# A change to a kernel

A Trainium2 kernel in raw Bass. Each change is traced through the code before it is run; then its result is given, and at the end why.

## The inputs

From the reference program:

~~~python
kernel_name = 'mk_vit_tower_cls_d1_tok_img4096_r4_da1356'
~~~

The reference program's inputs, by name, type and shape:

~~~text
x: float32 [64, 128, 64, 2]
cls_tok: float32 [1, 1, 1024]
L0_tok_log_dt: float32 [128]
L0_tok_B: float32 [128, 64, 2]
L0_tok_inv_A_real: float32 [128, 64]
L0_tok_A_imag: float32 [128, 64]
L0_attn_Lambda_ri: float32 [64, 2]
L0_attn_p_ri: float32 [64, 2]
L0_attn_q_ri: float32 [64, 2]
L0_attn_Vc_ri: float32 [64, 64, 2]
L0_attn_Ct_ri: float32 [1, 64, 2]
L0_attn_Bp: float32 [64, 1]
L0_attn_D: float32 [1]
L0_attn_log_step: float32 [1]
L0_ffn_W_base: float32 [1024, 1024]
L0_ffn_b_base: float32 [1024]
L0_ffn_W_router: float32 [8, 1024]
L0_ffn_b_router: float32 [8]
L0_ffn_lora_A: float32 [8, 1024, 16]
L0_ffn_lora_B: float32 [8, 16, 1024]
~~~

## The kernel

This version passes the check below. Parts that the changes do not touch are left out, as marked.

~~~python
from contextlib import ExitStack
import numpy as np
import concourse.bass as bass
from concourse import mybir
F32 = mybir.dt.float32
F32R = mybir.dt.float32r
I32 = mybir.dt.int32
U16 = mybir.dt.uint16
ALU = mybir.AluOpType
ACT = mybir.ActivationFunctionType
AX = mybir.AxisListType
P = 128
C = 64
H = 128
N = 64
L = 1024
NB = L // P
E = 8
RK = 16
ER = E * RK
AR = ER + E
WA = AR + L
CUTS = (0, 386, 774, WA)
NC = len(CUTS) - 1
TH = P // C
TILES = H // TH
NE, NF = 8, 16
PW = NB + NE + NF
EPS = 1e-5
MAGIC = 12582912.0
MAGIC13 = 1536.0
TWO_PI = float(np.float32(6.2831850))
INV_2PI = 0.15915494309189535
PI_PARTS = (6.28125, 0.0019350051879882812, 3.0198490e-07)
# ... lines 35 to 41 left out
def shape_tables():
    f = np.float32
    ident = np.eye(P, dtype=f)
    power = np.concatenate([128 * np.arange(NB), 16 * np.arange(NE), np.arange(NF)])
    phase = np.zeros((P, PW))
    phase[0::2, 0:NB + NE] = 0.25
    powers = np.concatenate([np.broadcast_to(power, (P, PW)), phase], 1).astype(f)
    half = np.pi * np.arange(L) / L
    half = np.stack([np.cos(half), np.sin(half)]).astype(f)
    ps = 2 * np.pi * np.outer(np.arange(P), np.arange(P)) / P
    r, s, q = np.arange(NB), np.arange(P), np.arange(NB)
    ang = 2 * np.pi * q[None, None, :] * (128 * r[None, :, None] + s[:, None, None]) / L
    twiddle = np.concatenate([np.cos(ang), -np.sin(ang)], 2) / L
    k = np.arange(1, E + 1)
    mean_of_top = np.tril(np.ones((E, E))) / k[:, None]
    sparse = np.concatenate([mean_of_top.ravel(), -1.0 / k])
    return {
        "k_ident": np.concatenate([ident, ident[::-1], np.cos(ps), np.sin(ps)], 1).astype(f),
        "k_powers": powers,
        "k_half": half,
        "k_twiddle": twiddle.reshape(P, NB * 2 * NB).astype(f),
        "k_sparse": np.broadcast_to(sparse, (P, E * E + E)).astype(f).copy(),
    }
def raw(t, offset, dims):
    return bass.AP(tensor=t.tensor, offset=offset, ap=[list(d) for d in dims])
def build(nc, a, out, dbg=None):
    with ExitStack() as ctx:
        def sb(name, shape, dt=F32):
            return ctx.enter_context(nc.sbuf_tensor(name, shape, dt))
        def sem(name):
            return ctx.enter_context(nc.semaphore(name))
        def psum(name, n):
            return ctx.enter_context(nc.psum_tensor(name, [P, n], F32))
        ident4 = sb("ident4", [P, 4 * P])
        ident, exch = ident4[:, 0:P], ident4[:, P:2 * P]
# ... lines 77 to 87 left out
        planes_t = sb("planes_t", [P, 7, P])
        size = sb("size", [P, H, PW])
        powers = sb("powers", [P, 2 * PW])
        x_in = sb("x_in", [C, 2, TH, P])
        x_swap = sb("x_swap", [C, 2, TH, P])
        turn_f, turn_l, turn_k = (sb(n, [P, TH, PW]) for n in ("turn_f", "turn_l", "turn_k"))
        angle, wave = sb("angle", [P, 2, TH, PW]), sb("wave", [P, 2, TH, PW])
        power = sb("power", [P, 2, 2, TH, PW])
# ... lines 96 to 99 left out
        q_hi, q_lo = sb("q_hi", [P, TH, P], F32R), sb("q_lo", [P, TH, P], F32R)
        h1_t = sb("h1_t", [P, NB, P])
        h1_hi, h1_lo = sb("h1_hi", [P, NB, P], F32R), sb("h1_lo", [P, NB, P], F32R)
        h1, h2 = sb("h1", [P, L]), sb("h2", [P, L])
        h2_halves, h2_turned = sb("h2_halves", [P, 2, L], U16), sb("h2_turned", [P, 2 * NB, P], U16)
        h2_t = sb("h2_t", [P, NB, P])
        h2_hi = sb("h2_hi", [P, 2, NB, P], F32R)
        h2_lo = sb("h2_lo", [P, 2, NB, P], F32R)
        h2_bias = sb("h2_bias", [P, 2, L])
# ... lines 109 to 122 left out
        kpad = nc.dram_tensor("kpad", [1, P + L], F32, kind="Internal").ap()
        p_x = psum("p_x", 512)
        p_a = psum("p_a", 1024)
        p_b = psum("p_b", 1024)
        p_f = psum("p_f", NC * 512)
        names = ("ld_exp ld_a ld_r ld_const ld_ssm ld_s4 ld_s4b ld_w0 ld_w1 ld_ar ld_misc ld_x0 ld_x1 k_out k_back stored0 stored1 "
                 "v_chain g_chain p_chain v_step g_step consts_g "
                 "exp_done em1_done coeff s4_d s4_sq s4_v s4_sum s4_at s4_b s4_k s4_kt s4_ktc t_rev t_hi_s t_split cum_mm cum_done "
                 "ssm_r ssm_s a_abs planes planes_t planes_c size_e size_done lb_hi_s lb_done "
                 "w_mean w_cent w_tr w_hi_s w_lo_s r_tr r_evac ar_mean ar_cent ar_done "
                 "angles waves turn_low power_done x_sw x_t g_prod g_done g_hi_s g_split q_done q_hi_s q_split "
                 "h1T h1_t h1hi h1lo h1row h1_sb mvar1 rs1 y_mm h2_s h2cut h2go h2turn h2_t h2hi h2lo mvar2 rs2 h2b "
                 "ar_mm base0 gated hwT hw_split u_done u_hi_s u_split t_sum_s0 t_sum_s t_sum_hi_s t_sum_done ld_bias o_mm fin").split()
        S = {n: sem(n) for n in names}
        block = ctx.enter_context(nc.Block())
        def chain(eng, name):
            count = [0]
            def link(ins):
                count[0] += 1
                ins.then_inc(S[name], 1)
                eng.wait_ge(S[name], count[0])
            return link
        SMALL = 48
# ... lines 146 to 148 left out
        def sm(n, w=N):
            return small[:, n, 0:w]
        LH = L // 2
# ... lines 152 to 161 left out
        u_hi, u_lo = t_hi[:, 6 * P:8 * P], t_lo[:, 6 * P:8 * P]
        cls_row = h2[0:1, :]
        router_rows = h1_t[0:E, :, :].rearrange("p k c -> p (k c)")
        k_rows = hw[0:NB, :]
        x_rows = a["x"].rearrange("c h n r -> c h (n r)")
        def heads(t):
            return bass.ds(TH * (t - 1), TH)
        def flat(t):
            return t[:, :, :, :].rearrange("p h a c -> p (h a c)")
        def flat_t(t):
            return t[:, :, :].rearrange("p k c -> p (k c)")
        def halves_of(words):
            return words.bitcast(U16).rearrange("p (l r) -> p r l", r=2)
        by_head_psum = p_a[:, :].rearrange("p (h a c) -> p h a c", h=TH, a=NB)
        def by_head(t):
            return t[:, :, :].rearrange("p a (h c) -> p h a c", h=TH)
        def bcast(ap, axis, count):
            shape = list(ap.shape)
            shape.insert(axis, count)
            return ap.unsqueeze(axis).broadcast_to(shape)
        def steps(eng, step):
            for t in range(3):
                step(t, t % 2, (t - 1) // 2)
            with eng.Fori(1, TILES // 2 - 1) as i:
                step(2 * i + 1, 1, i)
                step(2 * i + 2, 0, i)
            for t in range(TILES - 1, TILES + 2):
                step(t, t % 2, (t - 1) // 2)
        def step_chain(eng, name):
            count = [0]
            def own(ins):
                count[0] += 1
                ins.then_inc(S[name], 1)
            def start():
                count[0] = 0
                eng.sem_clear(S[name])
            own.start, own.wait = start, lambda: eng.wait_ge(S[name], count[0])
            return own
        mul, add, sub = ALU.mult, ALU.add, ALU.subtract
# ... lines 201 to 208 left out
            def tt(o, x, y, op):
                link(eng.tensor_tensor(o, x, y, op))
# ... lines 211 to 231 left out
        def _(sp):
            def load(dst, src, s):
                sp.dma_start(dst, src).then_inc(S[s], 16)
# ... lines 235 to 254 left out
            def load_w(i):
                sp.wait_ge(S["w_cent"], i - 1)
                load(res[:, i % 2, :], a["L0_ffn_W_base"][i * P:(i + 1) * P, :], f"ld_w{i % 2}")
            load_w(2)
            load_w(3)
            for k in range(NB):
                load(ar_raw[:, k, 0:ER].rearrange("p (e r) -> p e r", e=E),
                     raw(a["L0_ffn_lora_A"], k * P * RK, [[RK, P], [L * RK, E], [1, RK]]), "ld_ar")
            for t in (1, 2):
                load(x_in[:, t % 2, :, :], x_rows[:, TH * (t - 1):TH * t, :], f"ld_x{t % 2}")
            sp.wait_ge(S["s4_sum"], 1)
            load(lora_b, a["L0_ffn_lora_B"].rearrange("e r o -> (e r) o"), "ld_misc")
            load(cls_row, a["cls_tok"].rearrange("a b l -> (a b) l"), "ld_misc")
            sp.wait_ge(S["p_chain"], 2)
            sp.dma_start(raw(kpad, 0, [[P, 1], [1, P]]), zero_row[:, :]).then_inc(S["k_out"], 16)
            load_w(4)
            sp.wait_ge(S["s4_ktc"], 1)
            sp.dma_start(raw(kpad, P, [[P, NB], [1, P]]), k_rows).then_inc(S["k_out"], 16)
            load_w(5)
            sp.wait_ge(S["k_out"], 32)
            sp.wait_ge(S["r_tr"], 1)
            sp.dma_start(t_rev, raw(kpad, 1, [[1, P], [1, L]])).then_inc(S["k_back"], 16)
            load_w(6)
            load_w(7)
            sp.wait_ge(S["ar_done"], 2)
            load(bias, raw(a["L0_ffn_b_base"], 0, [[0, P], [1, L]]), "ld_bias")
            load(b_router, raw(a["L0_ffn_b_router"], 0, [[0, P], [1, E]]), "ld_bias")
            load(sparse, a["k_sparse"], "ld_bias")
            def load_x(t, par):
                load(x_in[:, par, :, :], x_rows[:, bass.ds(TH * (t - 1), TH), :], f"ld_x{par}")
            def store(t, par):
                for k in range(TH):
                    dst = out[:, bass.ds(TH * t + k - 1, 1), :].rearrange("c a l -> c (a l)")
                    sp.dma_start(dst, res[k * C:(k + 1) * C, par, :]).then_inc(S[f"stored{par}"], 16)
            def turn_h2(t):
                sp.wait_ge(S["h2cut"], t + 1)
                sp.sem_inc(S["h2go"], 1)
                sp.dma_start_transpose(h2_turned[:, :, :], h2_halves[:, :, :].rearrange("p r l -> p (r l)"))\
                    .then_inc(S["h2turn"], 16)
            turn_h2(0)
            sp.wait_ge(S["x_t"], 1)
            load_x(3, 1)
            turn_h2(1)
            sp.wait_ge(S["fin"], NC)
            sp.dma_start(out[:, 0:1, :].rearrange("c a l -> c (a l)"), res[0:C, 0, :]).then_inc(S["stored0"], 16)
            def turn(t, par, more):
                if more:
                    sp.wait_ge(S["x_t"], t + 1)
                    load_x(t + 3, 1 - par)
                if not (isinstance(t, int) and t == TILES):
                    turn_h2(t + 1)
                sp.wait_ge(S["fin"], NC * t + NC)
                store(t, par)
            with sp.Fori(0, TILES // 2 - 2) as i:
                turn(2 * i + 1, 1, True)
                turn(2 * i + 2, 0, True)
            for t in range(TILES - 3, TILES + 1):
                turn(t, t % 2, t + 3 <= TILES)
            sp.wait_ge(S["stored0"], 16 + 32 * (TILES // 2))
            sp.wait_ge(S["stored1"], 32 * (TILES // 2))
        def three(pe, o, x_hi, x_lo, y_hi, y_lo, start, stop):
            pe.matmul(o, x_hi, y_hi, start=start, stop=False)
            pe.matmul(o, x_hi, y_lo, start=False, stop=False)
            return pe.matmul(o, x_lo, y_hi, start=False, stop=stop)
# ... lines 319 to 327 left out
        def triangle(pe, bank, start, stop):
            hi = 4 * bank + 4
            for j in range(4 * bank, hi - 1):
                three(pe, p_a[:, j * P:hi * P], h1_hi[:, j, :], h1_lo[:, j, :], t_hi[:, 0:(hi - j) * P], t_lo[:, 0:(hi - j) * P],
                      start and j == 4 * bank, False)
            return pe.matmul(p_a[:, (hi - 1) * P:hi * P], h1_t[:, hi - 1, :], t_first[:, :], start=False, stop=stop)
        def product(c):
            return slice(512 * c, 512 * c + CUTS[c + 1] - CUTS[c]), slice(CUTS[c], CUTS[c + 1])
# ... lines 336 to 338 left out
        def _(pe):
# ... lines 340 to 394 left out
            for h in range(TH):
                for k in range(NB):
                    last = pe.matmul(pa[:, h, k, :], cls_row[:, k * P:(k + 1) * P], ones[0:1, 0:C], start=True, stop=True)
            last.then_inc(S["h1T"], 1)
            turn_w(7)
            pe.wait_ge(S["w_lo_s"], NB)
# ... lines 401 to 403 left out
            def step(t, par, turn):
                n = t if isinstance(t, int) else None
                cur, feed, nxt = n is None or n <= TILES, n is None or n >= 1, n is None or n < TILES
                prv = 1 - par
                if nxt:
                    pe.wait_ge(S["x_sw"], t + 1)
                    if feed:
                        pe.wait_ge(S["g_prod"], t)
                if cur:
                    pe.wait_ge(S["h1hi"], t + 1)
                    pe.wait_ge(S["h1lo"], t + 1)
                    if feed:
                        pe.wait_ge(S["h1_sb"], t)
                    for k in range(NB):
                        last = pe.transpose(p_b[:, k * P:(k + 1) * P], h1_t[:, k, :], ident)
                    last.then_inc(S["h1row"], 1)
                if nxt:
                    for h in range(TH):
                        pe.transpose(p_x[:, h * C:(h + 1) * C], x_in[:, prv, h, :], ident[0:C, 0:C])
                        last = pe.transpose(p_x[:, (TH + h) * C:(TH + h + 1) * C], x_swap[:, prv, h, :], ident[0:C, 0:C])
                    last.then_inc(S["x_t"], 1)
                if cur:
                    triangle(pe, 0, True, True).then_inc(S["y_mm"], 1)
                    triangle(pe, 1, True, False)
                    for i in range(2):
                        for x, out_block, at in ((2 + i, 4, 1 - i), (i, 6, 3 - i)):
                            last = three(pe, p_a[:, out_block * P:(out_block + 2) * P], h1_hi[:, x, :], h1_lo[:, x, :],
                                         t_sum_hi[:, at * P:(at + 2) * P], t_sum_lo[:, at * P:(at + 2) * P],
                                         False, i == 1 and out_block == 6)
                    pe.wait_ge(S["u_split"], t + 1)
                    if nxt:
                        pe.wait_ge(S["g_prod"], t + 1)
                    for i in range(2):
                        last = three(pe, p_x[:, 2 * P:4 * P], u_hi[:, i * P:(i + 1) * P], u_lo[:, i * P:(i + 1) * P],
                                     t_hi[:, (4 - i) * P:(6 - i) * P], t_lo[:, (4 - i) * P:(6 - i) * P], i == 0, i == 1)
                    last.then_inc(S["y_mm"], 1)
                if feed:
                    pe.wait_ge(S["h2hi"], t)
                    pe.wait_ge(S["h2lo"], t)
                    feed_forward(t, prv, 0, n)
                if cur:
                    pe.wait_ge(S["h2_s"], 2 * t + 2)
                if nxt:
                    pe.wait_ge(S["g_split"], t + 1)
                    pe.wait_ge(S["q_split"], t + 1)
                    for h in range(TH):
                        g_of = [g[:, h, :, :].rearrange("p a c -> p (a c)") for g in (g_hi, g_lo)]
                        last = three(pe, p_a[:, h * 512:(h + 1) * 512], q_hi[:, h, :], q_lo[:, h, :], *g_of, True, True)
                    last.then_inc(S["h1T"], 1)
                if feed:
                    feed_forward(t, prv, 1, n)
                    pe.wait_ge(S["gated"], t)
                    pe.transpose(p_x[:, 0:P], hw[:, :], ident).then_inc(S["hwT"], 1)
                    feed_forward(t, prv, 2, n)
                    pe.wait_ge(S["hw_split"], 2 * t)
                    for c in range(NC):
                        bank, w = product(c)
# ... lines 461 to 466 left out
            def feed_forward(t, prv, c, n):
                if n is None or n >= 2:
                    pe.wait_ge(S["fin"], NC * (t - 2) + c + 1)
                bank, w = product(c)
                for k in range(NB):
                    last = three(pe, p_f[:, bank], h2_hi[:, prv, k, :], h2_lo[:, prv, k, :], wa_hi[:, k, w], wa_lo[:, k, w],
                                 k == 0, c == 0 and k == NB - 1)
                if c == 0:
                    last.then_inc(S["ar_mm"], 1)
            steps(pe, step)
        @block.scalar
        def _(act):
# ... lines 479 to 486 left out
            def high_w(i):
                act.wait_ge(S["w_tr"], i + 1)
                act.activation(wa_hi[:, :, AR + i * P:AR + (i + 1) * P], turned(i), ACT.Copy).then_inc(S["w_hi_s"], 1)
            def waves(t):
                act.wait_ge(S["angles"], t)
                if not (isinstance(t, int) and t == 1):
                    act.wait_ge(S["power_done"], t - 1)
                act.activation(wave[:, :, :, :], angle[:, :, :, :], ACT.Sin, scale=TWO_PI).then_inc(S["waves"], 1)
# ... lines 495 to 528 left out
            act.wait_ge(S["cum_mm"], 2)
            act.activation(neg_cum[:, :], p_a[:, :], ACT.Copy, scale=-1.0).then_inc(S["cum_done"], 1)
            high_w(5)
            mean_w(7)
            act.wait_ge(S["ar_cent"], 1)
            act.activation(wa_hi[:, :, 0:AR], ar_raw, ACT.Copy).then_inc(S["ar_done"], 1)
            high_w(6)
            def high_q(t):
                act.wait_ge(S["q_done"], t)
                act.activation(q_hi[:, :, :], q_a[:, :, :], ACT.Copy).then_inc(S["q_hi_s"], 1)
            def swap(par):
                for r in range(2):
                    ins = act.activation(x_swap[:, par, :, r::2], x_in[:, par, :, 1 - r::2], ACT.Copy)
                ins.then_inc(S["x_sw"], 1)
            def high_u(t):
                act.wait_ge(S["u_done"], t + 1)
                act.activation(u_hi, u, ACT.Copy).then_inc(S["u_hi_s"], 1)
            def high_g(t):
                act.wait_ge(S["g_done"], t)
                act.activation(flat(g_hi), flat(g_a), ACT.Copy).then_inc(S["g_hi_s"], 1)
            def take_h1(t):
                act.wait_ge(S["h1T"], t + 1)
                act.activation(by_head(h1_t), by_head_psum, ACT.Copy).then_inc(S["h1_t"], 1)
                act.wait_ge(S["h1_t"], t + 1)
                act.activation(h1_hi[:, :, :], h1_t[:, :, :], ACT.Copy).then_inc(S["h1hi"], 1)
            take_h1(0)
            high_w(7)
            act.wait_ge(S["ld_x1"], 16)
            swap(1)
            waves(1)
            high_q(1)
            high_u(0)
            def step(t, par, turn):
                n = t if isinstance(t, int) else None
                cur, feed, nxt = n is None or n <= TILES, n is None or n >= 1, n is None or n < TILES
                if cur:
                    act.wait_ge(S["h1row"], t + 1)
                    if feed:
                        act.wait_ge(S["h2_s"], 2 * t)
                    act.activation(h1[:, :], p_b[:, :], ACT.Copy).then_inc(S["h1_sb"], 1)
                if nxt:
                    high_g(t + 1)
                if n is None or n < TILES - 1:
                    if feed:
                        act.wait_ge(S["x_t"], t)
                    act.wait_ge(S[f"ld_x{par}"], 16 * (turn + 2))
                    swap(par)
                if cur:
                    act.wait_ge(S["h2_s"], 2 * t + 2)
                    act.activation(h2_halves[:, :, :], halves_of(h2[:, :]), ACT.Copy).then_inc(S["h2cut"], 1)
                if nxt:
                    take_h1(t + 1)
                if feed:
                    act.wait_ge(S["hwT"], t)
                    if n is None or n >= 2:
                        act.wait_ge(S["o_mm"], NC * (t - 1))
                    act.activation(hw_hi[:, :], p_x[:, 0:P], ACT.Copy).then_inc(S["hw_split"], 1)
                if n is None or n < TILES - 1:
                    waves(t + 2)
                    high_q(t + 2)
                if nxt:
                    high_u(t + 1)
                if cur:
                    act.wait_ge(S["h2turn"], 16 * (t + 1))
                    if feed:
                        act.wait_ge(S["h2lo"], t)
                    act.activation(halves_of(flat_t(h2_t)), h2_turned[:, :, :].rearrange("p (r k) c -> p r (k c)", r=2), ACT.Copy)\
                        .then_inc(S["h2_t"], 1)
                    act.wait_ge(S["h2_t"], t + 1)
                    act.activation(h2_hi[:, par, :, :], h2_t[:, :, :], ACT.Copy).then_inc(S["h2hi"], 1)
            steps(act, step)
        @block.gpsimd
        def _(pool):
            pool.memset(ones[:, :], 1.0).then_inc(S["p_chain"], 1)
# ... lines 603 to 606 left out
            def centre_w(i):
                pool.wait_ge(S["w_mean"], i + 1)
                pool.tensor_scalar(h2_bias[:, i % 2, :], res[:, i % 2, :], w_mean[:, i:i + 1], 1.0, ALU.add, ALU.mult)\
                    .then_inc(S["w_cent"], 1)
# ... lines 611 to 658 left out
            def turns_low(t):
                pool.tensor_tensor(turn_l[:, :, :], bcast(planes_t[:, 2, heads(t)], 2, PW), bcast(powers[:, 0:PW], 1, TH), ALU.mult)\
                    .then_inc(S["turn_low"], 1)
            def make_powers(t, par):
                pool.wait_ge(S["waves"], t)
                own(pool.tensor_tensor(power[:, par, :, :, :], wave[:, :, :, :], bcast(size[:, heads(t), :], 1, 2), ALU.mult))
                own.wait()
                for k in range(2):
                    f = 3 + 2 * k
                    own(pool.tensor_tensor(uw_prod[:, k, :, :, :], power[:, par, :, :, 0:NB],
                                           bcast(planes_t[:, f:f + 2, heads(t)], 3, NB), ALU.mult))
                own.wait()
                last = pool.tensor_tensor(uw[:, par, :, :, :], uw_prod[:, :, 0, :, :], uw_prod[:, :, 1, :, :], ALU.add)
                last.then_inc(S["power_done"], 1)
            def make_q(par):
                z16 = [power[:, par, k, :, NB:NB + NE] for k in range(2)]
                z1_sin, z1_cos = (power[:, par, k, :, NB + NE:PW] for k in range(2))
                for q, x, y in ((q_a, z16[0], z1_cos), (q_b, z16[1], z1_sin)):
                    own(pool.tensor_tensor(q[:, :, :].rearrange("p h (i j) -> p h i j", i=NE), bcast(x, 3, NF), bcast(y, 2, NE), ALU.mult))
                own.wait()
                pool.tensor_tensor(q_a[:, :, :], q_a[:, :, :], q_b[:, :, :], ALU.add).then_inc(S["q_done"], 1)
            def make_u(t):
                if not (isinstance(t, int) and t >= TILES):
                    pool.wait_ge(S["q_done"], t + 1)
                pool.wait_ge(S["h1_t"], t + 1)
                pool.tensor_tensor(u.rearrange("p (k c) -> p k c", k=2), h1_t[:, 2:4, :], h1_t[:, 0:2, :], ALU.subtract)\
                    .then_inc(S["u_done"], 1)
            def step(t, par, turn):
                n = t if isinstance(t, int) else None
                cur, feed, nxt = n is None or n <= TILES, n is None or n >= 1, n is None or n < TILES
                prv = 1 - par
                own.start()
                if cur:
                    pool.wait_ge(S["u_hi_s"], t + 1)
                    pool.tensor_tensor(u_lo, u, u_hi.bitcast(F32), ALU.subtract).then_inc(S["u_split"], 1)
                if nxt:
                    pool.wait_ge(S["q_hi_s"], t + 1)
                    pool.wait_ge(S["h1T"], t + 1)
                    if n is None or n < TILES - 1:
                        pool.wait_ge(S["angles"], t + 1)
                    pool.tensor_tensor(q_lo[:, :, :], q_a[:, :, :], q_hi[:, :, :].bitcast(F32), ALU.subtract).then_inc(S["q_split"], 1)
                if n is None or n < TILES - 1:
                    turns_low(t + 2)
                if nxt:
                    pool.wait_ge(S["g_prod"], t + 1)
                    pool.tensor_tensor(flat(g_a), flat(g_a), flat(g_b), ALU.add).then_inc(S["g_done"], 1)
                if cur:
                    pool.wait_ge(S["mvar1"], t + 1)
                    if feed:
                        pool.wait_ge(S["h2_s"], 2 * t)
                    own(pool.tensor_tensor(v_eps[:, 0:1], mv1[:, 1:2], eps[:, :], ALU.add))
                    own.wait()
                    pool.tensor_tensor(rstd1[:, :], v_eps[:, 0:1], minus_half[:, :], ALU.pow).then_inc(S["rs1"], 1)
                if nxt:
                    pool.wait_ge(S["g_hi_s"], t + 1)
                    pool.tensor_tensor(flat(g_lo), flat(g_a), flat(g_hi).bitcast(F32), ALU.subtract).then_inc(S["g_split"], 1)
                if cur:
                    pool.wait_ge(S["h2_s"], 2 * t + 2)
                    if n is None or n >= 2:
                        pool.wait_ge(S["fin"], NC * (t - 1))
                    pool.tensor_tensor(h2_bias[:, par, :], h2[:, :], bias, ALU.add).then_inc(S["h2b"], 1)
                    pool.wait_ge(S["mvar2"], t + 1)
                    own(pool.tensor_tensor(v_eps[:, 1:2], mv2[:, 1:2], eps[:, :], ALU.add))
                    own.wait()
                    pool.tensor_tensor(rstd2[:, par, :], v_eps[:, 1:2], minus_half[:, :], ALU.pow).then_inc(S["rs2"], 1)
                if n is None or n < TILES - 1:
                    make_powers(t + 2, par)
                    make_q(par)
                if nxt:
                    make_u(t + 1)
            own.start()
            pool.wait_ge(S["planes_c"], 1)
            turns_low(1)
            for i in range(6, NB):
                centre_w(i)
            pool.wait_ge(S["size_done"], 1)
            make_powers(1, 1)
            make_q(1)
            make_u(0)
            pool.wait_ge(S["ld_bias"], 48)
            steps(pool, step)
        @block.vector
        def _(dve):
# ... lines 742 to 887 left out
            def phases(t):
                hs = heads(t)
                then(dve.tensor_tensor(turn_f[:, :, :], bcast(planes_t[:, 1, hs], 2, PW), bcast(powers[:, 0:PW], 1, TH), mul))
                then(dve.tensor_tensor(turn_f[:, :, :], turn_f[:, :, :], bcast(powers[:, PW:2 * PW], 1, TH), add))
                dve.wait_ge(S["turn_low"], t)
                then(dve.tensor_tensor(turn_k[:, :, :], turn_f[:, :, :], turn_l[:, :, :], add))
                then(dve.tensor_scalar(turn_k[:, :, :], turn_k[:, :, :], MAGIC, -MAGIC, add, add))
                then(dve.tensor_tensor(turn_f[:, :, :], turn_f[:, :, :], turn_k[:, :, :], sub))
                if not (isinstance(t, int) and t == 1):
                    dve.wait_ge(S["waves"], t - 1)
                then(dve.tensor_tensor(angle[:, 0, :, :], turn_f[:, :, :], turn_l[:, :, :], add))
                then(dve.tensor_scalar(turn_k[:, :, :], angle[:, 0, :, :], 0.25, None, ALU.is_gt))
                dve.scalar_tensor_tensor(out=angle[:, 1, :, :], in0=angle[:, 0, :, :], scalar=0.25, in1=turn_k[:, :, :],
                                         op0=add, op1=sub).then_inc(S["angles"], 1)
            def stats(src, s):
                for half in range(2):
                    ins = dve.bn_stats(st[:, s, half, :], src[:, 512 * half:512 * half + 512])
                own(ins)
            def aggregate(s, mv, name):
                own.wait()
                dve.bn_aggr(mv[:, :], st[:, s, :, :].rearrange("p a b -> p (a b)")).then_inc(S[name], 1)
            def products(t, par):
                dve.wait_ge(S["x_t"], t)
                dve.wait_ge(S["power_done"], t)
                for k, g in enumerate((g_a, g_b)):
                    x = p_x[:, k * TH * C:(k + 1) * TH * C].rearrange("p (h c) -> p h c", h=TH)
                    ins = dve.tensor_tensor(g[:, :, :, :], bcast(x, 2, NB), bcast(uw[:, par, k, :, :], 3, C), mul)
                ins.then_inc(S["g_prod"], 1)
            def gate_step(prv):
                then(dve.scalar_tensor_tensor(out=logit[:, :], in0=p_f[:, ER:AR], scalar=rstd2[:, prv, :], in1=b_router,
                                              op0=mul, op1=add))
                then(dve.max(top[:, :], logit[:, :]))
                then(dve.tensor_tensor(top_sums[:, :, :], sparse[:, 0:E * E].rearrange("p (k i) -> p k i", k=E),
                                       bcast(top[:, :], 1, E), mul))
                then(dve.tensor_reduce(tau[:, :], top_sums[:, :, :], AX.X, add))
                then(dve.tensor_tensor(tau[:, :], tau[:, :], sparse[:, E * E:E * E + E], add))
                then(dve.tensor_reduce(tau1[:, :], tau[:, :], AX.X, ALU.max))
                then(dve.tensor_scalar(gate[:, :], logit[:, :], tau1[:, :], 0.0, sub, ALU.max))
                dve.tensor_tensor(hw[:, :].rearrange("p (e r) -> p e r", e=E), p_f[:, 0:ER].rearrange("p (e r) -> p e r", e=E),
                                  bcast(gate[:, :], 2, RK), mul).then_inc(S["gated"], 1)
            def finish(prv, c, gated=True):
                at = 512 * c + (AR if c == 0 else 0)
                cols = slice(max(CUTS[c] - AR, 0), CUTS[c + 1] - AR)
                plus = res if c == 0 and gated else h2_bias
                return dve.scalar_tensor_tensor(out=res[:, prv, cols], in0=p_f[:, at:512 * c + CUTS[c + 1] - CUTS[c]],
                                                scalar=rstd2[:, prv, :], in1=plus[:, prv, cols], op0=mul, op1=add)
            def low_h1(t):
                dve.wait_ge(S["h1hi"], t + 1)
                dve.tensor_tensor(h1_lo[:, :, :], h1_t[:, :, :], h1_hi[:, :, :].bitcast(F32), sub).then_inc(S["h1lo"], 1)
            def step(t, par, turn):
# ... lines 938 to 941 left out
                if nxt:
                    if feed:
                        dve.wait_ge(S["g_split"], t)
                    products(t + 1, prv)
                if cur:
                    dve.wait_ge(S["h1_sb"], t + 1)
                    stats(h1, 0)
                    aggregate(0, mv1, "mvar1")
                if feed:
                    dve.wait_ge(S["h2hi"], t)
                    dve.tensor_tensor(h2_lo[:, prv, :, :], h2_t[:, :, :], h2_hi[:, prv, :, :].bitcast(F32), sub)\
                        .then_inc(S["h2lo"], 1)
                if cur and feed:
                    dve.wait_ge(S["h2cut"], t)
                    dve.wait_ge(S["h2b"], t)
                    dve.wait_ge(S["rs2"], t)
                def centre(half):
                    cols = slice(512 * half, 512 * half + 512)
                    dve.wait_ge(S["y_mm"], 2 * t + 1 + half)
                    own(dve.scalar_tensor_tensor(out=h2[:, cols], in0=neg_cum[:, cols], scalar=mv1[:, 0:1], in1=p_a[:, cols],
                                                 op0=mul, op1=add))
                if cur:
                    dve.wait_ge(S["mvar1"], t + 1)
                    centre(0)
                if cur:
# ... lines 967 to 971 left out
                    for half in range(2):
# ... lines 973 to 975 left out
                        dve.scalar_tensor_tensor(out=h2[:, cols], in0=h2[:, cols], scalar=rstd1[:, :], in1=h1[:, cols],
                                                 op0=mul, op1=add).then_inc(S["h2_s"], 1)
                    dve.wait_ge(S["h2_s"], 2 * t + 2)
                    stats(h2, 1)
                    aggregate(1, mv2, "mvar2")
                if feed:
                    dve.wait_ge(S["ar_mm"], t)
                    if not cur:
                        dve.wait_ge(S["rs2"], t)
                    gate_step(prv)
                    if n is None or n >= 3:
                        dve.wait_ge(S[f"stored{prv}"], 32 * turn - 16 * par)
                    finish(prv, 0, False).then_inc(S["base0"], 1)
                if n is None or n < TILES - 1:
                    phases(t + 2)
                if nxt:
                    low_h1(t + 1)
                if feed:
                    dve.wait_ge(S["hw_split"], 2 * t - 1)
                    dve.tensor_tensor(hw_lo[:, :], p_x[:, 0:P], hw_hi[:, :].bitcast(F32), sub).then_inc(S["hw_split"], 1)
                    for c in range(NC):
                        dve.wait_ge(S["o_mm"], NC * (t - 1) + 1 + c)
                        finish(prv, c).then_inc(S["fin"], 1)
            own.start()
            low_w(6)
# ... lines 1001 to 1005 left out
_INS = ["x", "cls_tok", "L0_tok_log_dt", "L0_tok_B", "L0_tok_inv_A_real", "L0_tok_A_imag", "L0_attn_Lambda_ri",
# ... lines 1007 to 1009 left out
def kernel(**inputs):
    import concourse.bacc as _bacc
    from concourse.bass_utils import run_bass_kernel_spmd as _run
    nc = _bacc.Bacc("TRN2", target_bir_lowering=False, num_devices=1, dynamic_dma_scratch_size=1024)
    arrays = {name: np.ascontiguousarray(inputs[name]) for name in _INS}
    arrays.update(shape_tables())
    aps = {name: nc.dram_tensor(f"in_{name}", x.shape, mybir.dt.from_np(x.dtype), kind="ExternalInput").ap()
           for name, x in arrays.items()}
    out = nc.dram_tensor("out_0", (C, H + 1, L), F32, kind="ExternalOutput").ap()
# ... lines 1019 to 1022 left out
~~~

## The check

Each version is built for the chip and then run in the instruction-level simulator with its race detector on. The run must end, and the outputs must be finite and agree with the reference within bounds. A version can fail by a data race, a semaphore race, a deadlock, NaN or inf, wrong values, a read of memory that it has not written, or a refusal by the build. The simulator fills memory that was never written with NaN and refuses most reads of bytes that still belong to an earlier tile. The race detector takes semaphore waits and drains, with what follows from them, as order. Queue order serves between TensorE's matmuls and transposes, except in the row-tile case below; on another engine it does not order a compute instruction's write after an earlier compute instruction's read, whatever the distance. It also counts as data races, when nothing orders them, two engines on one PSUM bank and 32-partition quadrant, reads included; two matmuls from different row tiles of one tiling mode into one bank and quadrant; and two Pool instructions in which different Q7 cores both read or both write the same 16 partitions, the cores being counted from each operand's start partition. A wait on an engine's compute instruction covers its earlier compute instructions. Most reads of SBUF or PSUM bytes last written under another tensor's name are refused, padding included.

## Change 1, to the kernel above

~~~diff
--- before.py
+++ after.py
@@ -88,8 +88,7 @@
         planes_t = sb("planes_t", [P, 7, P])
         size = sb("size", [P, H, PW])
         powers = sb("powers", [P, 2 * PW])
-        x_in = sb("x_in", [C, 2, TH, P])
-        x_swap = sb("x_swap", [C, 2, TH, P])
+        x_in = sb("x_in", [P, 2, 2 * TH * C])
         turn_f, turn_l, turn_k = (sb(n, [P, TH, PW]) for n in ("turn_f", "turn_l", "turn_k"))
         angle, wave = sb("angle", [P, 2, TH, PW]), sb("wave", [P, 2, TH, PW])
         power = sb("power", [P, 2, 2, TH, PW])
@@ -101,8 +100,8 @@
         h1_t = sb("h1_t", [P, NB, P])
         h1_hi, h1_lo = sb("h1_hi", [P, NB, P], F32R), sb("h1_lo", [P, NB, P], F32R)
         h1, h2 = sb("h1", [P, L]), sb("h2", [P, L])
-        h2_halves, h2_turned = sb("h2_halves", [P, 2, L], U16), sb("h2_turned", [P, 2 * NB, P], U16)
-        h2_t = sb("h2_t", [P, NB, P])
+        h2_t, h2_turned = sb("h2_t", [P, NB, P]), sb("h2_turned", [P, 2 * NB, P], U16)
+        h1_halves, h1_turned = sb("h1_halves", [P, 2, L], U16), sb("h1_turned", [P, 2 * NB, P], U16)
         h2_hi = sb("h2_hi", [P, 2, NB, P], F32R)
         h2_lo = sb("h2_lo", [P, 2, NB, P], F32R)
         h2_bias = sb("h2_bias", [P, 2, L])
@@ -130,8 +129,8 @@
                  "exp_done em1_done coeff s4_d s4_sq s4_v s4_sum s4_at s4_b s4_k s4_kt s4_ktc t_rev t_hi_s t_split cum_mm cum_done "
                  "ssm_r ssm_s a_abs planes planes_t planes_c size_e size_done lb_hi_s lb_done "
                  "w_mean w_cent w_tr w_hi_s w_lo_s r_tr r_evac ar_mean ar_cent ar_done "
-                 "angles waves turn_low power_done x_sw x_t g_prod g_done g_hi_s g_split q_done q_hi_s q_split "
-                 "h1T h1_t h1hi h1lo h1row h1_sb mvar1 rs1 y_mm h2_s h2cut h2go h2turn h2_t h2hi h2lo mvar2 rs2 h2b "
+                 "angles waves turn_low power_done x_ps g_prod g_done g_hi_s g_split q_done q_hi_s q_split "
+                 "h1T h1_t h1hi h1lo h1cut h1go h1turn h1_sb mvar1 rs1 y_mm h2_s h2cut h2go h2turn h2_t h2hi h2lo mvar2 rs2 h2b "
                  "ar_mm base0 gated hwT hw_split u_done u_hi_s u_split t_sum_s0 t_sum_s t_sum_hi_s t_sum_done ld_bias o_mm fin").split()
         S = {n: sem(n) for n in names}
         block = ctx.enter_context(nc.Block())
@@ -163,16 +162,19 @@
         cls_row = h2[0:1, :]
         router_rows = h1_t[0:E, :, :].rearrange("p k c -> p (k c)")
         k_rows = hw[0:NB, :]
-        x_rows = a["x"].rearrange("c h n r -> c h (n r)")
+        x_tiles = a["x"].rearrange("p t k h c -> p t (k h c)")
         def heads(t):
             return bass.ds(TH * (t - 1), TH)
         def flat(t):
             return t[:, :, :, :].rearrange("p h a c -> p (h a c)")
+        def halves_of(words):
+            return words.bitcast(U16).rearrange("p (l r) -> p r l", r=2)
+        def by_head_psum(bank):
+            return bank[:, :].rearrange("p (h a c) -> p h a c", h=TH, a=NB)
         def flat_t(t):
             return t[:, :, :].rearrange("p k c -> p (k c)")
-        def halves_of(words):
-            return words.bitcast(U16).rearrange("p (l r) -> p r l", r=2)
-        by_head_psum = p_a[:, :].rearrange("p (h a c) -> p h a c", h=TH, a=NB)
+        h2_halves = flat_t(h2_t).bitcast(U16)
+        x_psum = p_x[:, 0:2 * TH * C]
         def by_head(t):
             return t[:, :, :].rearrange("p a (h c) -> p h a c", h=TH)
         def bcast(ap, axis, count):
@@ -261,7 +263,7 @@
                 load(ar_raw[:, k, 0:ER].rearrange("p (e r) -> p e r", e=E),
                      raw(a["L0_ffn_lora_A"], k * P * RK, [[RK, P], [L * RK, E], [1, RK]]), "ld_ar")
             for t in (1, 2):
-                load(x_in[:, t % 2, :, :], x_rows[:, TH * (t - 1):TH * t, :], f"ld_x{t % 2}")
+                load(x_in[:, t % 2, :], x_tiles[:, t - 1, :], f"ld_x{t % 2}")
             sp.wait_ge(S["s4_sum"], 1)
             load(lora_b, a["L0_ffn_lora_B"].rearrange("e r o -> (e r) o"), "ld_misc")
             load(cls_row, a["cls_tok"].rearrange("a b l -> (a b) l"), "ld_misc")
@@ -281,35 +283,46 @@
             load(b_router, raw(a["L0_ffn_b_router"], 0, [[0, P], [1, E]]), "ld_bias")
             load(sparse, a["k_sparse"], "ld_bias")
             def load_x(t, par):
-                load(x_in[:, par, :, :], x_rows[:, bass.ds(TH * (t - 1), TH), :], f"ld_x{par}")
+                load(x_in[:, par, :], x_tiles[:, bass.ds(t - 1, 1), :].rearrange("p t f -> p (t f)"), f"ld_x{par}")
             def store(t, par):
                 for k in range(TH):
                     dst = out[:, bass.ds(TH * t + k - 1, 1), :].rearrange("c a l -> c (a l)")
                     sp.dma_start(dst, res[k * C:(k + 1) * C, par, :]).then_inc(S[f"stored{par}"], 16)
+            def turn_h1(t):
+                sp.wait_ge(S["h1cut"], t + 1)
+                sp.sem_inc(S["h1go"], 1)
+                sp.dma_start_transpose(h1_turned[:, :, :], h1_halves[:, :, :].rearrange("p r l -> p (r l)"))\
+                    .then_inc(S["h1turn"], 16)
             def turn_h2(t):
                 sp.wait_ge(S["h2cut"], t + 1)
                 sp.sem_inc(S["h2go"], 1)
-                sp.dma_start_transpose(h2_turned[:, :, :], h2_halves[:, :, :].rearrange("p r l -> p (r l)"))\
-                    .then_inc(S["h2turn"], 16)
+                sp.dma_start_transpose(h2_turned[:, :, :], h2_halves).then_inc(S["h2turn"], 16)
+            turn_h1(0)
+            sp.wait_ge(S["x_ps"], 1)
+            load_x(3, 1)
             turn_h2(0)
-            sp.wait_ge(S["x_t"], 1)
-            load_x(3, 1)
+            turn_h1(1)
+            sp.wait_ge(S["x_ps"], 2)
+            load_x(4, 0)
             turn_h2(1)
+            turn_h1(2)
             sp.wait_ge(S["fin"], NC)
             sp.dma_start(out[:, 0:1, :].rearrange("c a l -> c (a l)"), res[0:C, 0, :]).then_inc(S["stored0"], 16)
             def turn(t, par, more):
                 if more:
-                    sp.wait_ge(S["x_t"], t + 1)
-                    load_x(t + 3, 1 - par)
+                    sp.wait_ge(S["x_ps"], t + 2)
+                    load_x(t + 4, par)
                 if not (isinstance(t, int) and t == TILES):
                     turn_h2(t + 1)
+                if not (isinstance(t, int) and t + 2 > TILES):
+                    turn_h1(t + 2)
                 sp.wait_ge(S["fin"], NC * t + NC)
                 store(t, par)
             with sp.Fori(0, TILES // 2 - 2) as i:
                 turn(2 * i + 1, 1, True)
                 turn(2 * i + 2, 0, True)
             for t in range(TILES - 3, TILES + 1):
-                turn(t, t % 2, t + 3 <= TILES)
+                turn(t, t % 2, t + 4 <= TILES)
             sp.wait_ge(S["stored0"], 16 + 32 * (TILES // 2))
             sp.wait_ge(S["stored1"], 32 * (TILES // 2))
         def three(pe, o, x_hi, x_lo, y_hi, y_lo, start, stop):
@@ -405,24 +418,11 @@
                 n = t if isinstance(t, int) else None
                 cur, feed, nxt = n is None or n <= TILES, n is None or n >= 1, n is None or n < TILES
                 prv = 1 - par
-                if nxt:
-                    pe.wait_ge(S["x_sw"], t + 1)
-                    if feed:
-                        pe.wait_ge(S["g_prod"], t)
                 if cur:
                     pe.wait_ge(S["h1hi"], t + 1)
                     pe.wait_ge(S["h1lo"], t + 1)
                     if feed:
-                        pe.wait_ge(S["h1_sb"], t)
-                    for k in range(NB):
-                        last = pe.transpose(p_b[:, k * P:(k + 1) * P], h1_t[:, k, :], ident)
-                    last.then_inc(S["h1row"], 1)
-                if nxt:
-                    for h in range(TH):
-                        pe.transpose(p_x[:, h * C:(h + 1) * C], x_in[:, prv, h, :], ident[0:C, 0:C])
-                        last = pe.transpose(p_x[:, (TH + h) * C:(TH + h + 1) * C], x_swap[:, prv, h, :], ident[0:C, 0:C])
-                    last.then_inc(S["x_t"], 1)
-                if cur:
+                        pe.wait_ge(S["h2_s"], 2 * t)
                     triangle(pe, 0, True, True).then_inc(S["y_mm"], 1)
                     triangle(pe, 1, True, False)
                     for i in range(2):
@@ -441,14 +441,12 @@
                     pe.wait_ge(S["h2hi"], t)
                     pe.wait_ge(S["h2lo"], t)
                     feed_forward(t, prv, 0, n)
-                if cur:
-                    pe.wait_ge(S["h2_s"], 2 * t + 2)
                 if nxt:
                     pe.wait_ge(S["g_split"], t + 1)
                     pe.wait_ge(S["q_split"], t + 1)
                     for h in range(TH):
                         g_of = [g[:, h, :, :].rearrange("p a c -> p (a c)") for g in (g_hi, g_lo)]
-                        last = three(pe, p_a[:, h * 512:(h + 1) * 512], q_hi[:, h, :], q_lo[:, h, :], *g_of, True, True)
+                        last = three(pe, p_b[:, h * 512:(h + 1) * 512], q_hi[:, h, :], q_lo[:, h, :], *g_of, True, True)
                     last.then_inc(S["h1T"], 1)
                 if feed:
                     feed_forward(t, prv, 1, n)
@@ -536,48 +534,49 @@
             def high_q(t):
                 act.wait_ge(S["q_done"], t)
                 act.activation(q_hi[:, :, :], q_a[:, :, :], ACT.Copy).then_inc(S["q_hi_s"], 1)
-            def swap(par):
-                for r in range(2):
-                    ins = act.activation(x_swap[:, par, :, r::2], x_in[:, par, :, 1 - r::2], ACT.Copy)
-                ins.then_inc(S["x_sw"], 1)
+            def x_to_psum(t, par, turn):
+                act.wait_ge(S[f"ld_x{par}"], 16 * (turn + 1))
+                act.activation(x_psum, x_in[:, par, :], ACT.Copy).then_inc(S["x_ps"], 1)
             def high_u(t):
                 act.wait_ge(S["u_done"], t + 1)
                 act.activation(u_hi, u, ACT.Copy).then_inc(S["u_hi_s"], 1)
             def high_g(t):
                 act.wait_ge(S["g_done"], t)
                 act.activation(flat(g_hi), flat(g_a), ACT.Copy).then_inc(S["g_hi_s"], 1)
-            def take_h1(t):
+            def take_h1(t, bank):
                 act.wait_ge(S["h1T"], t + 1)
-                act.activation(by_head(h1_t), by_head_psum, ACT.Copy).then_inc(S["h1_t"], 1)
+                act.activation(by_head(h1_t), by_head_psum(bank), ACT.Copy).then_inc(S["h1_t"], 1)
                 act.wait_ge(S["h1_t"], t + 1)
                 act.activation(h1_hi[:, :, :], h1_t[:, :, :], ACT.Copy).then_inc(S["h1hi"], 1)
-            take_h1(0)
+            def part_h1(t):
+                act.activation(h1_halves[:, :, :], halves_of(flat_t(h1_t)), ACT.Copy).then_inc(S["h1cut"], 1)
+            take_h1(0, p_a)
+            part_h1(0)
             high_w(7)
-            act.wait_ge(S["ld_x1"], 16)
-            swap(1)
             waves(1)
+            high_u(0)
             high_q(1)
-            high_u(0)
+            x_to_psum(1, 1, 0)
             def step(t, par, turn):
                 n = t if isinstance(t, int) else None
                 cur, feed, nxt = n is None or n <= TILES, n is None or n >= 1, n is None or n < TILES
                 if cur:
-                    act.wait_ge(S["h1row"], t + 1)
+                    act.wait_ge(S["h1turn"], 16 * (t + 1))
                     if feed:
                         act.wait_ge(S["h2_s"], 2 * t)
-                    act.activation(h1[:, :], p_b[:, :], ACT.Copy).then_inc(S["h1_sb"], 1)
+                    act.activation(halves_of(h1[:, :]), h1_turned[:, :, :].rearrange("p (r k) c -> p r (k c)", r=2), ACT.Copy)\
+                        .then_inc(S["h1_sb"], 1)
                 if nxt:
                     high_g(t + 1)
-                if n is None or n < TILES - 1:
-                    if feed:
-                        act.wait_ge(S["x_t"], t)
-                    act.wait_ge(S[f"ld_x{par}"], 16 * (turn + 2))
-                    swap(par)
                 if cur:
                     act.wait_ge(S["h2_s"], 2 * t + 2)
-                    act.activation(h2_halves[:, :, :], halves_of(h2[:, :]), ACT.Copy).then_inc(S["h2cut"], 1)
+                    if feed:
+                        act.wait_ge(S["h2lo"], t)
+                    act.activation(h2_halves.rearrange("p (r l) -> p r l", r=2), halves_of(h2[:, :]), ACT.Copy).then_inc(S["h2cut"], 1)
                 if nxt:
-                    take_h1(t + 1)
+                    take_h1(t + 1, p_b)
+                    high_u(t + 1)
+                    part_h1(t + 1)
                 if feed:
                     act.wait_ge(S["hwT"], t)
                     if n is None or n >= 2:
@@ -585,17 +584,18 @@
                     act.activation(hw_hi[:, :], p_x[:, 0:P], ACT.Copy).then_inc(S["hw_split"], 1)
                 if n is None or n < TILES - 1:
                     waves(t + 2)
-                    high_q(t + 2)
-                if nxt:
-                    high_u(t + 1)
                 if cur:
                     act.wait_ge(S["h2turn"], 16 * (t + 1))
-                    if feed:
-                        act.wait_ge(S["h2lo"], t)
                     act.activation(halves_of(flat_t(h2_t)), h2_turned[:, :, :].rearrange("p (r k) c -> p r (k c)", r=2), ACT.Copy)\
                         .then_inc(S["h2_t"], 1)
                     act.wait_ge(S["h2_t"], t + 1)
                     act.activation(h2_hi[:, par, :, :], h2_t[:, :, :], ACT.Copy).then_inc(S["h2hi"], 1)
+                if n is None or n < TILES - 1:
+                    high_q(t + 2)
+                    act.wait_ge(S["g_prod"], t + 1)
+                    if feed:
+                        act.wait_ge(S["hw_split"], 2 * t)
+                    x_to_psum(t + 2, par, turn + 1)
             steps(act, step)
         @block.gpsimd
         def _(pool):
@@ -670,7 +670,8 @@
                 own.wait()
                 last = pool.tensor_tensor(uw[:, par, :, :, :], uw_prod[:, :, 0, :, :], uw_prod[:, :, 1, :, :], ALU.add)
                 last.then_inc(S["power_done"], 1)
-            def make_q(par):
+            def make_q(t, par):
+                pool.wait_ge(S["u_split"], t)
                 z16 = [power[:, par, k, :, NB:NB + NE] for k in range(2)]
                 z1_sin, z1_cos = (power[:, par, k, :, NB + NE:PW] for k in range(2))
                 for q, x, y in ((q_a, z16[0], z1_cos), (q_b, z16[1], z1_sin)):
@@ -678,19 +679,17 @@
                 own.wait()
                 pool.tensor_tensor(q_a[:, :, :], q_a[:, :, :], q_b[:, :, :], ALU.add).then_inc(S["q_done"], 1)
             def make_u(t):
-                if not (isinstance(t, int) and t >= TILES):
-                    pool.wait_ge(S["q_done"], t + 1)
                 pool.wait_ge(S["h1_t"], t + 1)
                 pool.tensor_tensor(u.rearrange("p (k c) -> p k c", k=2), h1_t[:, 2:4, :], h1_t[:, 0:2, :], ALU.subtract)\
                     .then_inc(S["u_done"], 1)
+            def low_u(t):
+                pool.wait_ge(S["u_hi_s"], t + 1)
+                pool.tensor_tensor(u_lo, u, u_hi.bitcast(F32), ALU.subtract).then_inc(S["u_split"], 1)
             def step(t, par, turn):
                 n = t if isinstance(t, int) else None
                 cur, feed, nxt = n is None or n <= TILES, n is None or n >= 1, n is None or n < TILES
                 prv = 1 - par
                 own.start()
-                if cur:
-                    pool.wait_ge(S["u_hi_s"], t + 1)
-                    pool.tensor_tensor(u_lo, u, u_hi.bitcast(F32), ALU.subtract).then_inc(S["u_split"], 1)
                 if nxt:
                     pool.wait_ge(S["q_hi_s"], t + 1)
                     pool.wait_ge(S["h1T"], t + 1)
@@ -721,11 +720,12 @@
                     own(pool.tensor_tensor(v_eps[:, 1:2], mv2[:, 1:2], eps[:, :], ALU.add))
                     own.wait()
                     pool.tensor_tensor(rstd2[:, par, :], v_eps[:, 1:2], minus_half[:, :], ALU.pow).then_inc(S["rs2"], 1)
+                if nxt:
+                    make_u(t + 1)
+                    low_u(t + 1)
                 if n is None or n < TILES - 1:
                     make_powers(t + 2, par)
-                    make_q(par)
-                if nxt:
-                    make_u(t + 1)
+                    make_q(t + 2, par)
             own.start()
             pool.wait_ge(S["planes_c"], 1)
             turns_low(1)
@@ -733,8 +733,9 @@
                 centre_w(i)
             pool.wait_ge(S["size_done"], 1)
             make_powers(1, 1)
-            make_q(1)
             make_u(0)
+            low_u(0)
+            make_q(1, 1)
             pool.wait_ge(S["ld_bias"], 48)
             steps(pool, step)
         @block.vector
@@ -907,10 +908,10 @@
                 own.wait()
                 dve.bn_aggr(mv[:, :], st[:, s, :, :].rearrange("p a b -> p (a b)")).then_inc(S[name], 1)
             def products(t, par):
-                dve.wait_ge(S["x_t"], t)
+                dve.wait_ge(S["x_ps"], t)
                 dve.wait_ge(S["power_done"], t)
                 for k, g in enumerate((g_a, g_b)):
-                    x = p_x[:, k * TH * C:(k + 1) * TH * C].rearrange("p (h c) -> p h c", h=TH)
+                    x = x_psum[:, k * TH * C:(k + 1) * TH * C].rearrange("p (h c) -> p h c", h=TH)
                     ins = dve.tensor_tensor(g[:, :, :, :], bcast(x, 2, NB), bcast(uw[:, par, k, :, :], 3, C), mul)
                 ins.then_inc(S["g_prod"], 1)
             def gate_step(prv):
@@ -947,10 +948,6 @@
                     dve.wait_ge(S["h1_sb"], t + 1)
                     stats(h1, 0)
                     aggregate(0, mv1, "mvar1")
-                if feed:
-                    dve.wait_ge(S["h2hi"], t)
-                    dve.tensor_tensor(h2_lo[:, prv, :, :], h2_t[:, :, :], h2_hi[:, prv, :, :].bitcast(F32), sub)\
-                        .then_inc(S["h2lo"], 1)
                 if cur and feed:
                     dve.wait_ge(S["h2cut"], t)
                     dve.wait_ge(S["h2b"], t)
@@ -986,13 +983,18 @@
                     if n is None or n >= 3:
                         dve.wait_ge(S[f"stored{prv}"], 32 * turn - 16 * par)
                     finish(prv, 0, False).then_inc(S["base0"], 1)
+                if nxt:
+                    low_h1(t + 1)
                 if n is None or n < TILES - 1:
                     phases(t + 2)
-                if nxt:
-                    low_h1(t + 1)
                 if feed:
                     dve.wait_ge(S["hw_split"], 2 * t - 1)
                     dve.tensor_tensor(hw_lo[:, :], p_x[:, 0:P], hw_hi[:, :].bitcast(F32), sub).then_inc(S["hw_split"], 1)
+                if cur:
+                    dve.wait_ge(S["h2hi"], t + 1)
+                    dve.tensor_tensor(h2_lo[:, par, :, :], h2_t[:, :, :], h2_hi[:, par, :, :].bitcast(F32), sub)\
+                        .then_inc(S["h2lo"], 1)
+                if feed:
                     for c in range(NC):
                         dve.wait_ge(S["o_mm"], NC * (t - 1) + 1 + c)
                         finish(prv, c).then_inc(S["fin"], 1)
@@ -1012,6 +1014,9 @@
     from concourse.bass_utils import run_bass_kernel_spmd as _run
     nc = _bacc.Bacc("TRN2", target_bir_lowering=False, num_devices=1, dynamic_dma_scratch_size=1024)
     arrays = {name: np.ascontiguousarray(inputs[name]) for name in _INS}
+    x = arrays["x"].reshape(C, TILES, TH, N, 2)
+    x = np.stack([x, x[..., ::-1]], 2)
+    arrays["x"] = np.ascontiguousarray(x.transpose(4, 5, 1, 2, 3, 0).reshape(P, TILES, 2, TH, C))
     arrays.update(shape_tables())
     aps = {name: nc.dram_tensor(f"in_{name}", x.shape, mybir.dt.from_np(x.dtype), kind="ExternalInput").ap()
            for name, x in arrays.items()}
~~~

### Trace

1. Hunks in order.
- Tensors: `x_in` becomes [P, 2, 256]; `x_swap` and the tensor `h2_halves` go; `h1_halves`, `h1_turned` arrive.
- Semaphores: `x_sw`, `x_t`, `h1row` go; `x_ps`, `h1cut`, `h1go`, `h1turn` arrive.
- Views: `x_tiles`; `h2_halves` now lies over `h2_t`; `x_psum` is `p_x[:, 0:256]`; `by_head_psum` takes a bank.
- SP: new load layout, `turn_h1`, x prefetch four tiles ahead.
- PE: h1 and x transposes go; h1 product goes to `p_b`; `p_a` guarded by `h2_s`.
- ACT: `x_to_psum`, `part_h1`, new order.
- Pool: `make_u`, `low_u` before `make_q`.
- DVE: `x_ps` wait, `h2_lo` moved to the end of its own tile's step, `low_h1` before `phases`.
- Host: x rearranged.

2. Host layout. `reshape(C, TILES, TH, N, 2)` gives c,t,h,n,r; the stack adds k at axis 2 with r reversed for k=1; `transpose(4, 5, 1, 2, 3, 0)` gives n,r,t,k,h,c. Partition is 2n+r, as the old "(n r)" had. Column k·128+h·64+c matches the slice in `products`, and the reversed copy equals `x_swap[..., r::2] = x_in[..., 1 - r::2]`. Values agree.

3. x load counts. TILES=64. Setup loads x1 and x2, then x3 after `x_ps` 1 and x4 after `x_ps` 2. `turn(t)` waits `x_ps` t+2 and loads t+4 into the same parity, whose previous tile t+2 has just been read. The loop ends at t=60, loading 64; t=61..64 get `more` false. ACT waits 16 for x1; at t=0 turn is -1, so `x_to_psum(2,0,0)` waits `ld_x0` 16; t=1 waits `ld_x1` 32; t=2i+2 wants 16(i+2), and x(2i+4) is exactly the (i+2)th even tile. At t=62 the last is x64. Counts fit.

4. Can ACT's write of `p_x` collide? It targets one PSUM bank, which the Trainium skill's PSUM page says two engines may not touch in the same quadrant at once, even at different columns. Before `x_to_psum(t+2)` ACT waits `g_prod` t+1 (DVE has read the old x), `hw_split` 2t (DVE's `hw_lo`, which itself followed ACT's `hw_hi` read), `hwT` t (PE transpose), and `h2_s` 2t+2, after PE's u product was finished (`y_mm` 2t+2) and h2 was completed. PE's next u product is in step t+1, behind `g_prod` t+2, which follows `x_ps` t+2. At t=64 there is no `g_prod` wait, but x64 was already consumed by `g_prod` 64 in step 63. Closed.

5. PE lost `pe.wait_ge(S["h2_s"], 2 * t + 2)` in mid-step. Does `hwT(t)` now hit DVE reading `p_x` for the centre? PE waits `gated` t, and `gate_step` comes after the centre and the h2 statistics on DVE; that wait covers earlier DVE instructions. For `p_a`, the next triangle waits `h2_s` 2t, after all `p_a` reads of step t-1. At t=0 `p_a` was read by `take_h1(0, p_a)`, and PE waits `h1hi` 1.

6. `p_b`. PE writes tile t+1 there in step t; the reader of tile t was `take_h1(t, p_b)`, finished before `h1hi` t+1, which PE awaits at the top. In step 0, any setup readers of `p_b` through `turned` are behind PE's `w_lo_s` NB wait and `h1lo`. The definition of `turned` is left out; the old code wrote `p_b` earlier than this version does.

The first `x_to_psum` is also earlier than old accesses: ACT has by then waited `h1T` 1, `w_tr` 8, `u_done` 1 and `q_done` 1, the last of which follows Pool's `planes_c` and `size_done`. Other setup readers of `p_x` are in lines left out and cannot be settled.

7. h1 by DMA. `h1_halves[l, r, k·128+ch]` is turned into `h1_turned[ch, r·8+k, l]`, and `halves_of(h1)` reassembles the words: the same mapping h2 already uses. Both transposes issue from SP, thus one stream; the skill's DMA page warns about two streams from different queues only. Operands are 2-byte and SBUF-destined.

`part_h1(t+1)` overwrites `h1_halves` after ACT's `h1turn` 16(t+1), so the DMA has read it. `h1_turned` is rewritten only after `h1cut` t+2, and ACT's copy into `h1` precedes that increment on ACT. Closed both ways.

8. ACT rewriting `h1_t`: does queue order alone stand between `part_h1(t)`'s read and `take_h1(t+1)`'s write? No: `h1cut` t+1 → SP → `h1turn` 16(t+1) → ACT gives the path. Pool's u read is behind `u_done` t+1, awaited in `high_u(t)`; DVE's `low_h1` and PE's reads lie before `h1T` t+2.

9. `h2_halves` over `h2_t`. In step t ACT waits `h2lo` t before writing halves; DVE's `h2_lo` for the prior tile waited `h2hi` t, so both the DVE read and ACT's own read are ordered before this write. The DMA reads, ACT waits `h2turn` 16(t+1), then writes words over the halves. The name stays `h2_t`, so no foreign-name read occurs. `h2_lo[:, par]` for tile t+2 is rewritten after DVE consumed every `o_mm` of step t+1, later on PE than the feed-forward using tile t.

10. u and q. The `make_q` wait on `u_split` suggests shared storage, though u's definition is left out. Supposing u shares `q_b`: `make_u(t+1)` follows Pool's `q_hi_s` t+1 wait, which follows `q_done` t+1. `make_q(t+2)` waits `u_split` t+2, which `low_u(t+1)` makes, itself behind `u_hi_s` t+2. In setup `u_split` reaches 1 before `make_q(1, 1)`. Pool's own read of `q_a` for `q_lo` precedes the rewrite by `q_split` → PE `h1T` t+2 → ACT `h1_t` t+2 → Pool. `u_hi` for t+1 follows `h1T` t+2, hence PE's u product of t.

11. Deadlock trial, step 0. SP issues `turn_h1(0)` once `h1cut` is 1, then awaits `x_ps` 1, supplied in ACT's setup. ACT enters, gets `h1turn` 16, does `high_g(1)`, `h2cut` 1, `take_h1(1)`, `high_u(1)`, `part_h1(1)`. SP issues `turn_h2(0)` then `turn_h1(1)`, in the order of ACT's increments. DVE does `low_h1(1)`, `phases(2)`; ACT does `waves(2)`, gets `h2turn` 16, posts `h2hi` 1; Pool makes u(1), powers(2), q(2); ACT's `high_q(2)` and x2 follow. SP gets `x_ps` 2.

Middle, `turn(t)`: `x_ps` t+2 comes at the end of ACT step t, needing only transposes already issued. Then `turn_h2(t+1)` and `turn_h1(t+2)` are issued before SP waits `fin` 3t+3 from DVE step t+1. That step's new `h2hi` t+2 wait needs just `turn_h2(t+1)`. ACT step t+2's h1 transpose is out as well. No cycle.

12. Tail. `turn(62)` sends `turn_h1(64)`; t=63 and 64 send none, matching `part_h1` up to tile 64. `turn_h2(64)` is sent at t=63. DVE posts `h2lo` 65 in step 64, which PE awaits in step 65. Stores keep their counts.

13. Space. Per partition: x_swap −2 KiB, `h2_halves` −4, new h1 pair +8, `x_in` unchanged: +2 KiB; the total cannot be formed. Semaphores grow by one. `h1go` is incremented and has no printed wait, like `h2go`. ACT may write fp32 into PSUM, so `x_to_psum` is legal.

14. Weighing. No printed line yields a fault. The riskiest new access is ACT's write of `p_x` for tile t+2; `act.wait_ge(S["hw_split"], 2 * t)` with the `g_prod` and `h2_s` waits closes it. The remaining doubt is setup aliases and `p_x` readers in unseen lines. The forecast is that it passes.

Verdict before the run: it passes the check (chance of passing: 83 in 100).

### Result

The version passed the check. It also gave the right result on a Trainium2 chip.

## Why change 1 passed

A near version failed with a data race:

~~~text
PsumBankConflict: PSUM bank conflict (core 0): PE WRITE(p_x) and the earlier DVE READ(p_x) both use PSUM bank 0, partitions 0-31, and nothing orders them: the earlier instruction is DVE instruction #130 and engine PE is only synchronized with DVE instructions through #128.
Prior Instruction I-2455 : DVE TensorTensor out=[dt.float32@g_b_set:[[1024, 128], [1, 1024]]] in=[dt.float32@p_x_set+128:[[512, 128], [64, 2], [0, 8], [1, 64]], dt.float32@uw_set+48:[[64, 128], [1, 16], [0, 64]]] op=AluOpType.mult  update:S[g_prod]++1
[cut]
~~~

From that version to this one:

~~~diff
--- before.py
+++ after.py
@@ -432,4 +432,6 @@
                                          False, i == 1 and out_block == 6)
                     pe.wait_ge(S["u_split"], t + 1)
+                    if nxt:
+                        pe.wait_ge(S["g_prod"], t + 1)
                     for i in range(2):
                         last = three(pe, p_x[:, 2 * P:4 * P], u_hi[:, i * P:(i + 1) * P], u_lo[:, i * P:(i + 1) * P],
~~~

The easiest place to break is `p_x`. It holds 512 fp32 columns per partition, one 2 KiB bank. ACT now fills columns 0 to 255 with x for tile t+1. DVE reads them in `products`, and PE writes the u product to `p_x[:, 2 * P:4 * P]`, columns 256 to 511. The columns are disjoint, but the check, like the PSUM page of the Trainium skill, orders engines by bank and 32-partition quadrant.

What holds it is `pe.wait_ge(S["g_prod"], t + 1)` before the u product. `u_split` says nothing about DVE's reads, and PE's next wait that follows from them, `g_split`, comes after the product.

The near version lacks just that wait. Its message names DVE's read of `p_x_set+128`, the second product, which carries `S[g_prod]++1`. PE was synchronized with DVE only through #128, and the read is #130. The PE instruction is not named; it is likely the first u-product matmul.

In the other direction, ACT's next x waits for `g_prod` t+1, `h2_s` 2t+2 and `hw_split` 2t, so it follows DVE's products, the u product and both `hw` reads.

The trace in hindsight. The forecast was right. Step 4 decided it: it treats `p_x` as one bank and places PE's next u product "behind `g_prod` t+2", which is the wait that the near version lacks. 

Recounted: 64 tiles; the x load in the loop ends at t=60 with tile 64; `h1turn` 16(t+1); +2 KiB per partition; one more semaphore.

Steps 5 and 6 leaned on left-out lines (what the centre reads from `p_x`, and the setup readers), and step 10 supposed where u is stored. The pass settles for this build the doubts about setup aliases, early `p_x` readers and the unformed space total.

To carry over. When another engine takes over filling part of a PSUM bank, list every access to that bank and quadrant, disjoint columns included, and find the wait that orders each pair of engines in both directions.
